# A change to a kernel

A Trainium2 kernel in raw Bass. Each change is traced through the code before it is run; then its result is given, and at the end why.

## The kernel

This version passes the check below. Parts that the changes do not touch are left out, as marked.

~~~python
from contextlib import ExitStack
import concourse.bass as bass
from concourse import mybir
F32 = mybir.dt.float32
BF16 = mybir.dt.bfloat16
FP8 = mybir.dt.float8e4
ALU = mybir.AluOpType
ACT = mybir.ActivationFunctionType
AX = mybir.AxisListType.X
P = 128
BATCH, L, D = 4, 512, 512
DC = 256
NS = 16
RANK = 16
TAPS = 4
F = 2048
# ... lines 17 to 23 stand in the diff
WCH = 2048
NW = D * F // P // WCH
LN_EPS, RMS_EPS, Q_EPS = 1e-5, 1e-6, 1e-5
MAGIC = 1.5 * 2.0 ** 23
CH = 2
NCH = NS // CH
POOLED = (1, 3)
OWN = [n for n in range(NS) if n // CH not in POOLED]
# ... lines 32 to 36 left out
DPARTS = -(-FK // DK)
HR = FK // 4
NB = 4
# ... lines 40 to 48 stand in the diff
    f_bn f_rr f_nm f_xn f_xs f_e f_xm f_xqp f_xqT f_gu f_t f_up f_a f_h f_sq f_mh f_rh f_hs f_hm
    f_hqp f_hqT f_dn f_o""".split()
def past(eng, sem, value):
    if value > 0:
        eng.wait_ge(sem, value)
# ... lines 54 to 61 stand in the diff
        def sb(name, shape, dt=F32):
            return stack.enter_context(nc.sbuf_tensor(name, shape, dt))
        def ps(name, shape, dt=F32):
            return stack.enter_context(nc.psum_tensor(name, shape, dt))
        dt_all = sb("dt_all", [P, UNITS, L])
        x1 = dt_all[:, :, :].rearrange("p s (t c) -> p s t c", t=NT)
        u_all = sb("u_all", [P, UNITS, L])
        u_in = [u_all[:, i, :] for i in range(2)]
        c_bc = [u_all[:, 2 + CH * j:2 + CH * j + CH, :] for j in range(NP)]
# ... lines 71 to 77 stand in the diff
        ones = sb("ones", [P, P])
        neg_half = sb("neg_half", [P, UNITS])
        neg_magic = sb("neg_magic", [P, 1])
# ... lines 81 to 87 stand in the diff
        w_mean = sb("w_mean", [P, 3])
        w_inv = sb("w_inv", [P, 3])
        k_gate = sb("k_gate", [P, 1])
        k_prod = sb("k_prod", [P, 1])
        k_out = sb("k_out", [P, 1])
# ... lines 93 to 99 stand in the diff
        szT = sb("szT", [P, NT * P])
        st_x = sb("st_x", [P, UNITS, 6])
        w_xp_sb = sb("w_xp_sb", [P, NT, NPROJ])
        w_cv = sb("w_cv", [P, NT, TAPS])
        b_cv = sb("b_cv", [P, NT])
        b_bc = sb("b_bc", [P, NS, L])
        area_f = sb("area_f", [P, NW * WCH])
        area_s = sb("area_s", [P, 10752])
        h_main = carve(area_f, 0, F)
        hqT = [carve(area_f, 2048 + 1024 * i, F // 2, BF16).rearrange("p (k t) -> p k t", t=P) for i in range(2)]
        xn = carve(area_f, 4608, D)
        xqT = [carve(area_f, 5120 + 256 * i, D // 2, BF16).rearrange("p (k t) -> p k t", t=P) for i in range(2)]
        o_buf = [carve(area_f, 5632 + D * i, D) for i in range(2)]
        st6 = carve(area_f, 6656, 6)
        mv = carve(area_f, 6664, 2)
        sm = carve(area_f, 6672, 32)
        sq_out = carve(area_f, 6704, F // 2, BF16)
        h_late = carve(area_s, 0, F)
        db = [carve(area_s, 1024 * i, 1024).rearrange("p (n l) -> p n l", n=CH) for i in range(NDB)]
        h_st = [carve(area_s, 4096 + L * i, L) for i in range(NH)]
        p_st = [carve(area_s, 5632 + L * i, L) for i in range(NH)]
        du = [carve(area_s, 7168 + L * i, L) for i in range(2)]
        du_skip = carve(area_s, 8192, L)
# ... lines 123 to 147 stand in the diff
            return wq_gu[:, c, :, m, :] if m < 2 else wq_dn[:, NT * c:NT * c + NT, :]
        def as_ternary(m, v):
            return v.rearrange("p (c f) -> p c f", f=GW if m < 2 else D)
        def raw(m, c):
            return stage[m][:, c * WCH:(c + 1) * WCH]
        abs_out = wq_dn[:, 0:2 * NT, :].rearrange("p k d -> p (k d)").bitcast(BF16)
        def gate_bank(c):
            return pG[(c + 1) % 2]
# ... lines 156 to 158 left out
            return x1[:, (t // NT) * NT:(t // NT) * NT + NT, t % NT, :]
        def col(i):
            return sm[:, i:i + 1]
# ... lines 162 to 169 stand in the diff
            def load_u(s):
                past(sp, S["s_du"], s - 1)
                past(sp, S["s_skip"], s - 1)
                sp.dma_start(u_in[s % 2], u_rows[s]).then_inc(S[f"d_u{s % 2}"], 16)
            def load_c(b):
                for j in range(NP):
                    past(sp, S["s_pmul"], (b * NT - 1) * NP + j + 1)
                    n = NS + CH * POOLED[j]
                    sp.dma_start(c_bc[j], bc_rows[b, n:n + CH, :].partition_broadcast(P)).then_inc(S[f"d_c{j}"], 16)
# ... lines 179 to 185 left out
            def load_b(b):
                for q in range(4):
                    past(sp, S["s_dbu"], (b * NT - 1) * NCH + 2 * q + 2)
                    sp.dma_start(b_bc[:, 4 * q:4 * q + 4, :], bc_rows[b, 4 * q:4 * q + 4, :].partition_broadcast(P)).then_inc(S[f"d_bbc{q}"], 16)
# ... lines 190 to 225 stand in the diff
            load_unit(2)
            load_u(2)
            sp.wait_ge(S["k_p3"], 2 * NW)
            sp.dma_start(stage[2].rearrange("p (k d) -> p k d", k=FK), w_down.rearrange("(k p) d -> p k d", p=P)).then_inc(S["c_g2"], 16)
# ... lines 230 to 239 left out
            for t in range(UNITS - 7, UNITS):
                store(t)
            sp.wait_ge(S["d_out0"], 16 * UNITS // 2)
# ... lines 243 to 292 stand in the diff
                    pe.wait_ge(S["s_ccur"], s + 1)
                past(pe, S["s_mul"], s * NO + m - 1)
                for k in range(NT):
                    mm = pe.transpose(pC[:, m % 2, k * P:(k + 1) * P], c_cur[:, k, n:n + 1].to_broadcast([P, P]), ident[:, :])
                mm.then_inc(S["s_cb"], 1)
            def y_part(src, first=False, last=False):
                for k in range(NT):
                    mm = pe.matmul(pY[:, k * P:(k + 1) * P], src[:, k * P:(k + 1) * P], ident[:, :], is_transpose=True,
                                   start=(first and k == 0), stop=(last and k == NT - 1), skip_group_check=True)
                return mm
# ... lines 303 to 308 left out
            def y_sum_pooled(s, j):
                pe.wait_ge(S["s_pmul"], s * NP + j + 1)
                for i in range(CH):
                    mm = y_part(hp[j][:, i, :])
                mm.then_inc(S["s_pytr"], 1)
            def z_transpose(s, done):
                pe.wait_ge(S["s_sz"], s + 1)
                past(pe, S["f_o"], done)
                for i, src in enumerate((zt, zn)):
                    for k in range(NT):
                        mm = pe.matmul(pT[:, k * P:(k + 1) * P], src[:, k * P:(k + 1) * P], ident[:, :], is_transpose=True,
                                       start=(i == 0 and k == 0), stop=(i == 1 and k == NT - 1), skip_group_check=True)
                mm.then_inc(S["s_szp"], 1)
            def xq_transpose(t, bank):
                pe.wait_ge(S["f_xm"], t + 1)
                for k in range(NT):
                    mm = pe.transpose(bank[:, k * P:(k + 1) * P], xn[:, k * P:(k + 1) * P], ident[:, :])
                mm.then_inc(S["f_xqp"], 1)
            def gate_up(t, c, shared):
# ... lines 328 to 332 left out
                for k in range(NT):
                    mm = pe.matmul(gate_bank(c)[:, :], xqT[t % 2][:, k, :], wq_gu[:, k, c, :, :].rearrange("p m f -> p (m f)"),
                                   start=(k == 0), stop=(k == NT - 1))
                mm.then_inc(S["f_gu"], 1)
            def hq_transpose(t, r, banks):
# ... lines 338 to 341 left out
                for k in range(4):
                    mm = pe.transpose(banks[r % len(banks)][:, k * P:(k + 1) * P], h_of(t)[:, (4 * r + k) * P:(4 * r + k + 1) * P], ident[:, :])
                mm.then_inc(S["f_hqp"], 1)
            def down(t, part, z_done):
# ... lines 346 to 349 left out
                for k in range(part * DK, min(part * DK + DK, FK)):
                    mm = pe.matmul(pT[:, :], hqT[t % 2][:, k, :], wq_dn[:, k, :], start=(k == 0), stop=(k == FK - 1))
                if part == DPARTS - 1:
                    mm.then_inc(S["f_dn"], 1)
            two = (pG[1], pG[0])
            for s in range(UNITS):
                t1, t2, t3 = s - NT, s - NT - 1, s - NT - 2
                for n in range(NS + 1):
# ... lines 358 to 365 left out
                    if n == NS - 1:
                        pe.wait_ge(S["s_skip"], s + 1)
                        y_part(du_skip).then_inc(S["s_skd"], 1)
# ... lines 369 to 372 left out
                    if t1 >= 0 and n == 5:
                        past(pe, S["f_a"], FC * t1)
                        xq_transpose(t1, pG[0])
# ... lines 376 to 384 left out
                    if s == 0 and n == 0:
                        w_total(1)
                    if s == 2 and n == 10:
                        w_total(2)
            def xq_late(t):
                pe.wait_ge(S["s_y"], UNITS)
                pe.wait_ge(S["f_xqT"], t)
                xq_transpose(t, pY[:, :])
# ... lines 393 to 402 left out
            for t in range(UNITS - NT + 1, UNITS + 2):
                for c in range(FC):
# ... lines 405 to 408 left out
                    if c == 6 and t + 1 < UNITS:
                        xq_late(t + 1)
                    if c >= 4 and t - 1 < UNITS:
# ... lines 412 to 439 stand in the diff
            gp.tensor_tensor(z_rstd[:, :], z_rstd[:, :], neg_half[:, :], ALU.pow).then_inc(S["k_zs"], 1)
            gp.wait_ge(S["k_zs"], 2)
# ... lines 442 to 449 stand in the diff
                gp.tensor_tensor(dt_all[:, s, :], szT[:, :], xr[s % 2], ALU.add).then_inc(S["s_x1"], 1)
            def z_gate(s):
                gp.wait_ge(S["s_zt"], s + 1)
                gp.tensor_tensor(zt[:, :], zt[:, :], zn[:, :], ALU.mult).then_inc(S["s_sz"], 1)
            def x_rstd(t):
                gp.wait_ge(S["f_bn"], 3 * t + 3)
                past(gp, S["f_xn"], t)
                gp.tensor_tensor(col(RR), col(VE), neg_half[:, 0:1], ALU.pow).then_inc(S["f_rr"], 1)
                gp.wait_ge(S["f_rr"], t + 1)
                gp.tensor_scalar(col(NMR), mv[:, 0:1], col(RR), -1.0, ALU.mult, ALU.mult).then_inc(S["f_nm"], 1)
            def h_rstd(t):
                gp.wait_ge(S["f_sq"], 2 * t + 2)
                past(gp, S["f_hs"], 4 * t)
                gp.tensor_tensor(col(RH), col(SS), neg_half[:, 0:1], ALU.pow).then_inc(S["f_rh"], 1)
# ... lines 464 to 469 stand in the diff
                gp.wait_ge(S["s_scan"], s * NS + CH * POOLED[j] + CH)
                gp.tensor_tensor(hp[j], hp[j], c_bc[j], ALU.mult).then_inc(S["s_pmul"], 1)
            def times_b(s, c):
# ... lines 473 to 476 left out
                past(gp, S["s_scan"], s * NS + CH * (c - NDB) + CH)
                gp.tensor_tensor(db[c % NDB], du[s % 2].rearrange("p (a l) -> p a l", a=1).to_broadcast([P, CH, L]),
                                 b_bc[:, CH * c:CH * c + CH, :], ALU.mult).then_inc(S["s_dbu"], 1)
            def times_up(t, c):
# ... lines 481 to 486 stand in the diff
                t1, t2 = s - NT, s - NT - 1
                for n in range(NS + 1):
# ... lines 489 to 520 left out
                    x_rstd(t + 1)
                h_rstd(t - 1)
# ... lines 523 to 595 stand in the diff
            act.wait_ge(S["k_zs"], 4)
            def w_scale(m, c):
                act.wait_ge(S["k_wm"], 3 * m + 3)
                act.wait_ge(S["k_ws"], m + 1)
                act.activation(raw(m, c), raw(m, c), ACT.Copy, scale=w_inv[:, m:m + 1], bias=MAGIC).then_inc(S["k_p1"], 1)
            def normalise(t):
                act.wait_ge(S["f_nm"], t + 1)
                past(act, S["f_xqp"], t)
                act.activation(xn.rearrange("p (a c) -> p a c", a=NT), tile_x1(t), ACT.Identity, scale=col(RR), bias=col(NMR)).then_inc(S["f_xn"], 1)
            def scale_x(t):
                act.wait_ge(S["f_xs"], 4 * t + 4)
                act.activation(xn, xn, ACT.Copy, scale=col(XS), bias=MAGIC).then_inc(S["f_xm"], 1)
# ... lines 608 to 611 left out
                act.activation(col(EC[t % 2]), col(R2), ACT.Square, scale=k_prod[:, :]).then_inc(S["f_e"], 1)
            def copy_xqT(t, bank):
                act.wait_ge(S["f_xqp"], t + 1)
                past(act, S["f_gu"], FC * (t - 1))
                act.activation(xqT[t % 2], bank.rearrange("p (k t) -> p k t", t=P), ACT.Copy, bias=-MAGIC).then_inc(S["f_xqT"], 1)
            def gate_tanh(t, c, with_up):
                act.wait_ge(S["f_gu"], FC * t + c + 1)
                past(act, S["f_h"], FC * t + c - NB + 1)
                act.activation(t_buf[c % NB], gate_bank(c)[:, 0:GW], ACT.Tanh, scale=col(CS[t % 2])).then_inc(S["f_t"], 1)
                if with_up:
                    act.activation(up_buf[c % NB], gate_bank(c)[:, GW:2 * GW], ACT.Copy).then_inc(S["f_up"], 1)
            def squares(t):
# ... lines 624 to 628 left out
                act.activation(col(SS), col(SS), ACT.Identity, bias=col(EC[t % 2])).then_inc(S["f_sq"], 1)
            def scale_h(t, r):
                act.wait_ge(S["f_hs"], 4 * t + 4)
                quarter = h_of(t)[:, 4 * r * P:(4 * r + 4) * P]
                act.activation(quarter, quarter, ACT.Copy, scale=col(FAC), bias=MAGIC).then_inc(S["f_hm"], 1)
            def copy_hqT(t, r, banks):
                act.wait_ge(S["f_hqp"], HR * t + r + 1)
                past(act, S["f_dn"], t - 1)
                act.activation(hqT[t % 2][:, 4 * r:4 * r + 4, :], banks[r % len(banks)].rearrange("p (k t) -> p k t", t=P),
                               ACT.Copy, bias=-MAGIC).then_inc(S["f_hqT"], 1)
            def exponential(s, n):
                past(act, S["s_scan"], s * NS + n - 1)
                act.activation(pA[:, n % 2, :], dt_all[:, s, :], ACT.Exp, scale=a_neg[:, s % NT, n:n + 1]).then_inc(S["s_exp"], 1)
            def z_norm(s):
                act.wait_ge(S[f"d_xz{s % 2}"], (s // 2) * 16 + 16)
                past(act, S["s_szp"], s)
                act.activation(zn[:, :], xz[s % 2], ACT.Identity, scale=z_rstd[:, s:s + 1], bias=z_nmr[:, s:s + 1]).then_inc(S["s_zn"], 1)
                act.wait_ge(S["s_zn"], s + 1)
                act.activation(zt[:, :], zn[:, :], ACT.Tanh, scale=0.5).then_inc(S["s_zt"], 1)
            def z_copy(s):
                act.wait_ge(S["s_szp"], s + 1)
                past(act, S["s_x1"], s)
                act.activation(szT[:, :], pT[:, :], ACT.Copy, scale=tgate[:, 0:1]).then_inc(S["s_szT"], 1)
# ... lines 652 to 664 stand in the diff
                    if n == 0 and t2 >= 0:
                        gate_tanh(t2, FC - 2, True)
# ... lines 667 to 677 left out
                    if n == 6 and t1 >= 0:
                        copy_xqT(t1, pG[0])
# ... lines 680 to 692 left out
                    if s == 0 and n >= 4 and n % 2 == 0 and n < 4 + 2 * NW:
                        w_scale(1, n // 2 - 2)
                    if s == 1 and n % 2 == 0 and n < 2 * NW:
                        w_sign(1, n // 2)
                    if s == 2 and n % 2 == 1 and n < 1 + 2 * NW:
                        if n == 1:
                            act.wait_ge(S["c_g2"], 16)
                        w_abs(2, n // 2)
                    if s == 3 and n % 2 == 0 and n < 2 * NW:
                        w_scale(2, n // 2)
                    if s == 3 and n % 2 == 0 and 8 <= n < 8 + 2 * NW:
# ... lines 704 to 712 left out
            copy_xqT(t, pY[:, :])
# ... lines 714 to 726 left out
            copy_xqT(t + 1, pY[:, :])
            for t in range(UNITS - NT + 1, UNITS + 1):
                squares(t - 1)
                for c in range(FC):
# ... lines 731 to 746 left out
                    if c == 7:
                        if t + 1 < UNITS:
                            copy_xqT(t + 1, pY[:, :])
                        copy_hqT(t - 1, 2, p_late)
                copy_hqT(t - 1, 3, p_late)
# ... lines 752 to 779 stand in the diff
                dve.tensor_reduce(mean, p_mean[m][:, 0:NW], AX, ALU.add).then_inc(S["k_wm"], 1)
                dve.wait_ge(S["k_wm"], 3 * m + 1)
                dve.tensor_scalar(mean, mean, 1.0 / (F * D), Q_EPS, ALU.mult, ALU.max).then_inc(S["k_wm"], 1)
# ... lines 783 to 785 left out
                if m == 1:
                    dve.tensor_scalar(k_gate[:, :], w_mean[:, 0:1], 0.5, None, ALU.mult).then_inc(S["k_a"], 1)
                    dve.tensor_scalar(k_prod[:, :], w_inv[:, 0:1], 2.0 * (F * RMS_EPS) ** 0.5, w_inv[:, 1:2],
# ... lines 789 to 833 stand in the diff
                dve.bn_stats(st6, tile_x1(t)).then_inc(S["f_bn"], 1)
                dve.wait_ge(S["f_bn"], 3 * t + 1)
                past(dve, S["f_nm"], t)
                dve.bn_aggr(mv, st6).then_inc(S["f_bn"], 1)
                dve.wait_ge(S["f_bn"], 3 * t + 2)
                dve.tensor_scalar(col(VE), mv[:, 1:2], 1.0 + RMS_EPS, RMS_EPS * LN_EPS, ALU.mult, ALU.add).then_inc(S["f_bn"], 1)
            def x_scales(t):
                m2 = col(M2)
                dve.wait_ge(S["f_xn"], t + 1)
                dve.tensor_reduce(m2, xn, AX, ALU.max, apply_absolute_value=True).then_inc(S["f_xs"], 1)
                dve.wait_ge(S["f_xs"], 4 * t + 1)
                dve.tensor_scalar(m2, m2, Q_EPS, 1.0 / 127.0, ALU.max, ALU.mult).then_inc(S["f_xs"], 1)
# ... lines 846 to 848 left out
                dve.tensor_scalar(col(CS[t % 2]), m2, k_gate[:, :], None, ALU.mult).then_inc(S["f_xs"], 1)
            def gated(t, c, with_up):
                dve.wait_ge(S["f_t" if with_up else "f_up"], (FC * t + c + 1) if with_up else up_count(t, c))
                dve.scalar_tensor_tensor(out=t_buf[c % NB], in0=t_buf[c % NB], scalar=1.0, in1=gate_bank(c)[:, 0:GW],
                                         op0=ALU.add, op1=ALU.mult).then_inc(S["f_a"], 1)
            def up_count(t, c):
                return FC * t + c + 1
            def times_up(t, c):
                dve.wait_ge(S["f_a"], FC * t + c + 1)
                dve.tensor_tensor(h_of(t)[:, c * GW:(c + 1) * GW], t_buf[c % NB], gate_bank(c)[:, GW:2 * GW], ALU.mult).then_inc(S["f_h"], 1)
            def h_max(t):
                dve.wait_ge(S["f_h"], FC * t + FC)
                dve.tensor_reduce(col(MH), h_of(t), AX, ALU.max, apply_absolute_value=True).then_inc(S["f_mh"], 1)
            def h_scales(t):
                dve.wait_ge(S["f_rh"], t + 1)
                dve.wait_ge(S["f_mh"], t + 1)
                dve.tensor_scalar(col(M3), col(MH), col(RH), Q_EPS / ROOT_F, ALU.mult, ALU.max).then_inc(S["f_hs"], 1)
                dve.wait_ge(S["f_hs"], 4 * t + 1)
                dve.reciprocal(col(REC2), col(M3)).then_inc(S["f_hs"], 1)
                dve.tensor_scalar(col(OSC[t % 2]), col(M3), k_out[:, :], None, ALU.mult).then_inc(S["f_hs"], 1)
                dve.wait_ge(S["f_hs"], 4 * t + 3)
                dve.tensor_scalar(col(FAC), col(REC2), 127.0, col(RH), ALU.mult, ALU.mult).then_inc(S["f_hs"], 1)
            def output(t):
                dve.wait_ge(S["f_dn"], t + 1)
                past(dve, S[f"d_out{t % 2}"], (t // 2) * 16)
                dve.scalar_tensor_tensor(out=o_buf[t % 2].rearrange("p (a c) -> p a c", a=NT),
                                         in0=pT[:, :].rearrange("p (a c) -> p a c", a=NT), scalar=col(OSC[t % 2]),
                                         in1=tile_x1(t), op0=ALU.mult, op1=ALU.add).then_inc(S["f_o"], 1)
            def scan(s, n):
                dve.wait_ge(S["s_exp"], s * NS + n + 1)
# ... lines 879 to 888 left out
                dve.tensor_tensor_scan(h, pA[:, n % 2, :], db[(n // CH) % NDB][:, n % CH, :], 0.0, ALU.mult, ALU.add).then_inc(S["s_scan"], 1)
            def times_c(s, n):
                m = OWN.index(n)
                dve.wait_ge(S["s_scan"], s * NS + n + 1)
                dve.wait_ge(S["s_cb"], s * NO + m + 1)
                past(dve, S["s_ytr"], s * NO + m - NH + 1)
                dve.tensor_tensor(p_st[m % NH], h_st[m % NH], pC[:, m % 2, :], ALU.mult).then_inc(S["s_mul"], 1)
            def gated_y(s):
                dve.wait_ge(S["s_ytr"], NO * (s + 1))
                dve.wait_ge(S["s_szT"], s + 1)
                dve.tensor_tensor(szT[:, :], pY[:, :], szT[:, :], ALU.mult).then_inc(S["s_y"], 1)
            for s in range(UNITS):
                t1, t2, t3 = s - NT, s - NT - 1, s - NT - 2
                for n in range(NS + 1):
                    if n < NS:
# ... lines 904 to 959 left out
_OUT = (BATCH, L, D)
def kernel(**inputs):
# ... lines 962 to 967 left out
    arrays = {
        "x": a["x"],
        "ctxT": a["ctx_1024"].transpose(0, 2, 1),
# ... lines 971 to 987 left out
    bc_rows = nc.dram_tensor("bc_rows", (BATCH, 2 * NS, L), F32, kind="Internal").ap()
# ... lines 989 to 993 left out
~~~

## The check

Each version is built for the chip and then run in the instruction-level simulator with its race detector on. The run must end, and the outputs must be finite and agree with the reference within bounds. A version can fail by a data race, a semaphore race, a deadlock, NaN or inf, wrong values, a read of memory that it has not written, or a refusal by the build. The simulator fills memory that was never written with NaN and refuses most reads of bytes that still belong to an earlier tile. The race detector takes semaphore waits and drains, with what follows from them, as order. Queue order serves between TensorE's matmuls and transposes, except in the row-tile case below; on another engine it does not order a compute instruction's write after an earlier compute instruction's read, whatever the distance. It also counts as data races, when nothing orders them, two engines on one PSUM bank and 32-partition quadrant, reads included; two matmuls from different row tiles of one tiling mode into one bank and quadrant; and two Pool instructions in which different Q7 cores both read or both write the same 16 partitions, the cores being counted from each operand's start partition. A wait on an engine's compute instruction covers its earlier compute instructions. Most reads of SBUF or PSUM bytes last written under another tensor's name are refused, padding included.

## Change 1, to the kernel above

~~~diff
--- before.py
+++ after.py
@@ -17,7 +17,8 @@
 NT = D // P
 UNITS = BATCH * NT
 KC = DC // P
-NPROJ = RANK + 2 * NS
+NPROJ = 64
+BROW = 32
 GW = 256
 FC = F // GW
 FK = F // P
@@ -40,9 +41,8 @@
 VE, RR, NMR, M2, XS, R2, SS, RH, M3, REC2, FAC, MH = range(12)
 CS, EC, OSC = (14, 15), (16, 17), (18, 19)
 ROOT_F = F ** 0.5
-SEMAPHORES = """c_small c_ctx0 c_ctx c_x c_w c_bst c_ust c_g0 c_g1 c_g2
-    k_const k_acc k_tap k_conv k_th k_u k_px k_xdp k_xd k_tr k_xdT k_v k_av k_e k_ln k_d1 k_mx k_c k_dt
-    k_st k_zs k_a
+SEMAPHORES = """c_a c_small c_ctx0 c_ctx1 c_ctx2 c_ctx3 c_x c_w c_bst c_ust c_g0 c_g1 c_g2
+    k_const k_acc k_lag2 k_tap k_conv k_u k_px k_xp k_rows k_tr k_xdT k_v k_dt k_st k_zs k_a
     k_abs k_abv k_ws k_wm k_p1 k_p3
     d_xz0 d_xz1 d_xr0 d_xr1 d_bbc0 d_bbc1 d_bbc2 d_bbc3 d_c0 d_c1 d_u0 d_u1 d_out0 d_out1
     s_ccur s_exp s_dbu s_scan s_mul s_pmul s_pytr s_cb s_ytr s_du s_skip s_skd s_zn s_zt s_sz s_szp s_szT s_y s_x1
@@ -54,8 +54,6 @@
 def carve(area, at, cols, dt=F32):
     v = area[:, at:at + cols]
     return v if dt == F32 else v.bitcast(dt)
-def before(m, c):
-    return NW * m + c - NW // 2 if m else min(c, NW // 2)
 def build(nc, x, ctxT, g_x, g_f, w_in, w_conv, b_conv, w_xp, w_dt, b_dt, a_log, d_skip, w_gate, w_up, w_down,
           bc_rows, u_rows, out):
     with ExitStack() as stack:
@@ -71,7 +69,7 @@
         hp = [u_all[:, 2 + CH * (NP + j):2 + CH * (NP + j) + CH, :] for j in range(NP)]
         t_buf = [u_all[:, 10 + i // 2, GW * (i % 2):GW * (i % 2) + GW] for i in range(NB)]
         up_buf = [u_all[:, 12 + i // 2, GW * (i % 2):GW * (i % 2) + GW] for i in range(NB)]
-        row_scale = sb("row_scale", [P, 1])
+        one_row = sb("one_row", [P, 1])
         wq_gu = sb("wq_gu", [P, NT, FC, 2, GW], FP8)
         wq_dn = sb("wq_dn", [P, FK, D], FP8)
         ident = sb("ident", [P, P])
@@ -81,7 +79,6 @@
         a_raw = sb("a_raw", [P, NT, NS])
         a_neg = sb("a_neg", [P, NT, NS])
         d_raw = sb("d_raw", [P, NT])
-        d_half = sb("d_half", [P, NT])
         g_raw = sb("g_raw", [P, 2])
         tgate = sb("tgate", [P, 2])
         w_sum = sb("w_sum", [P, 3 * NW])
@@ -93,7 +90,7 @@
         z_mv = sb("z_mv", [P, UNITS, 2])
         z_rstd = sb("z_rstd", [P, UNITS])
         z_nmr = sb("z_nmr", [P, UNITS])
-        xdT = sb("xdT", [P, BATCH, NT, NPROJ])
+        xdT = sb("xdT", [P, BATCH, NT, 2 * NS])
         c_cur = sb("c_cur", [P, NT, NS])
         zn = sb("zn", [P, L])
         zt = sb("zt", [P, L])
@@ -123,25 +120,21 @@
         xz = [carve(area_s, 8704 + L * i, L) for i in range(2)]
         xr = [carve(area_s, 9728 + L * i, L) for i in range(2)]
         stage = [b_bc[:, :, :].rearrange("p n l -> p (n l)"), area_f[:, :], area_f[:, :]]
-        ctx_sb = carve(area_s, 0, 4096).rearrange("p (k b l) -> p k b l", k=KC, b=BATCH)
-        xc = [carve(area_s, 4096 + L * i, L) for i in range(NT)]
-        xb = [carve(area_s, 8704 + L * i, L) for i in range(NT)]
-        th = [zn[:, :], zt[:, :], szT[:, :], carve(area_s, 7680, L)]
+        ctx_sb = carve(area_s, 0, 4096).rearrange("p (b k l) -> p b k l", b=BATCH, k=KC)
+        xc = [carve(area_s, 4096 + L * i, L) for i in range(4)] + [zn[:, :]]
         w_in_sb = carve(area_s, 6144, 1024).rearrange("p (k e) -> p k e", k=KC)
-        w_dt_sb = carve(area_s, 7168, 512)
-        xd = carve(area_s, 7680, 512)
-        dtl = carve(area_s, 8192, 512)
-        l_buf = [carve(area_s, L * i, L) for i in range(NT)]
-        d_buf = [carve(area_s, L * (NT + i), L) for i in range(NT)]
+        xb = [carve(area_s, 8704 + L * i, L) for i in range(4)] + [carve(area_s, 7168, L)]
+        w_dt_sb = carve(area_s, 8192, L)
+        rows = [zt[:, :], szT[:, :]]
         pA = ps("pA", [P, 2, 512])
         pC = ps("pC", [P, 2, 512])
         pY = ps("pY", [P, 512])
         pG = [ps("pG0", [P, 512]), ps("pG1", [P, 512])]
         pT = ps("pT", [P, 512])
         px = [pA[:, 0, :], pA[:, 1, :], pC[:, 0, :], pC[:, 1, :]]
-        pv = [pG[0][:, :], pG[1][:, :], pA[:, 0, :], pA[:, 1, :]]
+        pv = [pG[i % 2][:, :] for i in range(2 * NT)] + px + [pG[0][:, :], pG[1][:, :], px[0], px[1]]
         p_late = px
-        p_mean = (pC[:, 0, :], pG[1][:, :], pG[0][:, :])
+        p_mean = (pY[:, 2 * P:], pG[1][:, :], pG[0][:, :])
         S = {n: stack.enter_context(nc.semaphore(n)) for n in SEMAPHORES}
         block = stack.enter_context(nc.Block())
         def ternary(m, c):
@@ -162,8 +155,8 @@
         @block.sync
         def _(sp):
             def store_bc(b):
-                sp.wait_ge(S["k_xd"], 2 * b + 2)
-                sp.dma_start(bc_rows[b], xd[RANK:NPROJ, :]).then_inc(S["c_bst"], 16)
+                sp.wait_ge(S["k_rows"], b + 1)
+                sp.dma_start(bc_rows[b], rows[b % 2][BROW:NPROJ, :]).then_inc(S["c_bst"], 16)
             def store_u(b):
                 sp.wait_ge(S["k_u"], NT * b + NT)
                 sp.dma_start(u_rows[NT * b:NT * b + NT].rearrange("s p l -> p s l"), u_all[:, NT * b:NT * b + NT, :]).then_inc(S["c_ust"], 16)
@@ -190,36 +183,44 @@
             def store(t):
                 sp.wait_ge(S["f_o"], t + 1)
                 sp.dma_start(out[t // NT, (t % NT) * P:(t % NT + 1) * P, :], o_buf[t % 2]).then_inc(S[f"d_out{t % 2}"], 16)
-            for b in range(BATCH):
-                sp.dma_start(ctx_sb[:, :, b, :], ctxT[b].rearrange("(k p) l -> p k l", p=P)).then_inc(S["c_ctx" if b else "c_ctx0"], 16)
-                if b == 0:
-                    sp.dma_start(w_in_sb, w_in.rearrange("(k p) e -> p k e", p=P)).then_inc(S["c_small"], 16)
-                    sp.dma_start(w_cv[:, :, :], w_conv).then_inc(S["c_small"], 16)
-                    sp.dma_start(b_cv[:, :], b_conv).then_inc(S["c_small"], 16)
-            sp.dma_start(stage[0].rearrange("p (k f) -> p k f", k=NT), w_gate.rearrange("(k p) f -> p k f", p=P)).then_inc(S["c_g0"], 16)
-            sp.dma_start(w_xp_sb[:, :, :], w_xp.rearrange("(t p) n -> p t n", p=P)).then_inc(S["c_w"], 16)
+            def load_ctx(b):
+                sp.dma_start(ctx_sb[:, b, :, :], ctxT[b].rearrange("(k p) l -> p k l", p=P)).then_inc(S[f"c_ctx{b}"], 16)
+            load_ctx(0)
+            sp.dma_start(w_in_sb, w_in.rearrange("(k p) e -> p k e", p=P)).then_inc(S["c_small"], 16)
+            sp.dma_start(w_cv[:, :, :], w_conv).then_inc(S["c_small"], 16)
+            sp.dma_start(b_cv[:, :], b_conv).then_inc(S["c_small"], 16)
+            sp.dma_start(a_raw[:, :, :], a_log).then_inc(S["c_a"], 16)
+            load_ctx(1)
+            load_ctx(2)
+            sp.wait_ge(S["k_const"], 1)
+            sp.dma_start(w_xp_sb[:, :, 0:RANK], w_xp[:, 0:RANK].rearrange("(t p) n -> p t n", p=P)).then_inc(S["c_w"], 16)
+            sp.dma_start(w_xp_sb[:, :, BROW:NPROJ], w_xp[:, RANK:RANK + 2 * NS].rearrange("(t p) n -> p t n", p=P)).then_inc(S["c_w"], 16)
             sp.dma_start(w_dt_sb[0:RANK, :], w_dt).then_inc(S["c_w"], 16)
             sp.dma_start(w_dt_sb[RANK:RANK + 1, :], b_dt.rearrange("(a n) -> a n", a=1)).then_inc(S["c_w"], 16)
-            sp.dma_start(a_raw[:, :, :], a_log).then_inc(S["c_w"], 16)
             sp.dma_start(d_raw[:, :], d_skip).then_inc(S["c_w"], 16)
             sp.dma_start(g_raw[:, 0:1], g_x.rearrange("(a n) -> a n", a=1).partition_broadcast(P)).then_inc(S["c_w"], 16)
             sp.dma_start(g_raw[:, 1:2], g_f.rearrange("(a n) -> a n", a=1).partition_broadcast(P)).then_inc(S["c_w"], 16)
+            load_ctx(3)
+            sp.dma_start(stage[0].rearrange("p (k f) -> p k f", k=NT), w_gate.rearrange("(k p) f -> p k f", p=P)).then_inc(S["c_g0"], 16)
             sp.dma_start(dt_all[:, :, :], x.rearrange("b (t p) f -> p (b t) f", p=P)).then_inc(S["c_x"], 16)
             sp.dma_start(stage[1].rearrange("p (k f) -> p k f", k=NT), w_up.rearrange("(k p) f -> p k f", p=P)).then_inc(S["c_g1"], 16)
-            for b in range(BATCH):
-                store_u(b)
+            store_u(0)
             store_bc(0)
+            store_u(1)
+            store_bc(1)
+            store_u(2)
+            store_bc(2)
+            store_u(3)
+            sp.wait_ge(S["k_p3"], NW)
             sp.wait_ge(S["c_bst"], 16)
-            sp.wait_ge(S["k_p3"], NW)
             load_b(0)
-            sp.wait_ge(S["k_u"], UNITS)
+            sp.wait_ge(S["k_conv"], UNITS)
             load_unit(0)
             load_unit(1)
-            for b in range(1, BATCH):
-                store_bc(b)
+            store_bc(3)
             sp.wait_ge(S["c_bst"], 16 * BATCH)
             sp.wait_ge(S["c_ust"], 16 * BATCH)
-            sp.wait_ge(S["k_xdp"], BATCH)
+            sp.wait_ge(S["k_xp"], BATCH)
             load_u(0)
             load_u(1)
             load_c(0)
@@ -243,50 +244,73 @@
             sp.wait_ge(S["d_out1"], 16 * UNITS // 2)
         @block.tensor
         def _(pe):
-            def project(b):
-                for t in range(NT):
-                    past(pe, S["k_tap"], 4 * (2 * b + t // 2) - 4)
-                    for k in range(KC):
-                        mm = pe.matmul(px[t], w_in_sb[:, k, t * P:(t + 1) * P], ctx_sb[:, k, b, :], start=(k == 0), stop=(k == KC - 1))
-                    mm.then_inc(S["k_px"], 1)
+            def project(i):
+                b, t = i // NT, i % NT
+                if t == 0:
+                    pe.wait_ge(S[f"c_ctx{b}"], 16)
+                past(pe, S["k_tap"], i - 3)
+                for k in range(KC):
+                    mm = pe.matmul(px[i % 4], w_in_sb[:, k, t * P:(t + 1) * P], ctx_sb[:, b, k, :], start=(k == 0), stop=(k == KC - 1))
+                mm.then_inc(S["k_px"], 1)
             def w_total(m):
-                pe.wait_ge(S["k_abs"], before(m, NW))
-                pe.wait_ge(S["k_abv"], NW // 2)
+                if m < 2:
+                    pe.wait_ge(S["k_abv"], NW * m + NW)
+                else:
+                    pe.wait_ge(S["k_abs"], NW)
                 pe.matmul(p_mean[m][:, 0:NW], ones[:, :], w_sum[:, NW * m:NW * m + NW], start=True, stop=True).then_inc(S["k_ws"], 1)
             def x_proj(b):
                 pe.wait_ge(S["k_u"], NT * b + NT)
+                past(pe, S["k_rows"], b)
+                for k in range(NT):
+                    mm = pe.matmul(pT[0:NPROJ, :], w_xp_sb[:, k, :], u_all[:, b * NT + k, :], start=(k == 0), stop=(k == NT - 1))
+                mm.then_inc(S["k_xp"], 1)
+            def rows_transpose(b):
+                pe.wait_ge(S["k_rows"], b + 1)
                 past(pe, S["k_xdT"], b)
                 for t in range(NT):
-                    for k in range(NT):
-                        mm = pe.matmul(pT[:, t * NPROJ:(t + 1) * NPROJ], u_all[:, b * NT + k, t * P:(t + 1) * P], w_xp_sb[:, k, :],
-                                       start=(k == 0), stop=(k == NT - 1))
-                mm.then_inc(S["k_xdp"], 1)
-            pe.wait_ge(S["k_const"], 5)
+                    mm = pe.transpose(pY[:, 2 * NS * t:2 * NS * (t + 1)], rows[b % 2][BROW:NPROJ, t * P:(t + 1) * P], ident[BROW:NPROJ, BROW:NPROJ])
+                mm.then_inc(S["k_tr"], 1)
+            def dt_proj(i):
+                b, t = i // NT, i % NT
+                pe.wait_ge(S["k_rows"], b + 1)
+                if i < 2 * NT:
+                    past(pe, S["k_dt"], i - 1)
+                elif i < 3 * NT:
+                    pe.wait_ge(S["k_tap"], NT + i + 1)
+                else:
+                    pe.wait_ge(S["k_dt"], 2 * NT if t < 2 else 2 * NT + t - 1)
+                pe.matmul(pv[i], w_dt_sb[0:RANK + 1, t * P:(t + 1) * P], rows[b % 2][0:RANK + 1, :], start=True, stop=True).then_inc(S["k_v"], 1)
             pe.wait_ge(S["c_small"], 48)
-            pe.wait_ge(S["c_ctx0"], 16)
-            project(0)
-            pe.wait_ge(S["c_ctx"], 16 * (BATCH - 1))
-            for b in range(1, BATCH):
-                project(b)
+            for i in range(2 * NT):
+                project(i)
+            pe.wait_ge(S["k_const"], 7)
             pe.wait_ge(S["c_w"], 7 * 16)
             x_proj(0)
-            for b in range(BATCH):
-                pe.wait_ge(S["k_xdT"], b + 1)
-                past(pe, S["k_xd"], 2 * b)
-                for t in range(NT):
-                    mm = pe.transpose(pY[0:NPROJ, t * P:(t + 1) * P], xdT[:, b, t, :], ident[:, :])
-                mm.then_inc(S["k_tr"], 1)
-                if b == 0:
-                    pe.wait_ge(S["k_u"], UNITS)
-                    w_total(0)
-                if b + 1 < BATCH:
-                    x_proj(b + 1)
-                pe.wait_ge(S["k_xd"], 2 * b + 2)
-                for t in range(NT):
-                    past(pe, S["k_mx"], b * NT + t - 3)
-                    pe.matmul(pv[t], w_dt_sb[0:RANK + 1, t * P:(t + 1) * P], dtl[0:RANK + 1, :], start=True, stop=True).then_inc(S["k_v"], 1)
+            project(8)
+            project(9)
+            rows_transpose(0)
+            project(10)
+            project(11)
+            x_proj(1)
+            dt_proj(0)
+            dt_proj(1)
+            rows_transpose(1)
+            w_total(0)
+            x_proj(2)
+            project(12)
+            for j in range(1, NT):
+                dt_proj(2 * j)
+                dt_proj(2 * j + 1)
+                project(12 + j)
+            rows_transpose(2)
+            for t in range(NT):
+                dt_proj(2 * NT + t)
+            x_proj(3)
+            for t in range(NT):
+                dt_proj(3 * NT + t)
+            rows_transpose(3)
             pe.wait_ge(S["k_dt"], UNITS)
-            pe.wait_ge(S["c_bst"], 16 * BATCH)
+            pe.wait_ge(S["k_xdT"], BATCH)
             def c_bcast(s, n):
                 m = OWN.index(n)
                 if m == 0:
@@ -412,28 +436,22 @@
                         hq_transpose(t - 1, c - 4, p_late)
         @block.gpsimd
         def _(gp):
+            gp.memset(w_xp_sb[:, :, :], 0.0).then_inc(S["k_const"], 1)
             gp.memset(ident[:, :], 0.0).then_inc(S["k_const"], 1)
+            gp.memset(one_row[:, :], 0.0).then_inc(S["k_const"], 1)
+            gp.memset(neg_magic[:, :], -MAGIC).then_inc(S["k_const"], 1)
             gp.memset(ones[:, :], 1.0).then_inc(S["k_const"], 1)
-            gp.memset(neg_half[:, :], -0.5).then_inc(S["k_const"], 1)
-            gp.wait_ge(S["k_const"], 3)
+            gp.wait_ge(S["k_const"], 5)
             gp.affine_select(out=ident[:, :], in_=ident[:, :], compare_op=ALU.not_equal, fill=1.0, base=0,
                              pattern=[[-1, P]], channel_multiplier=1).then_inc(S["k_const"], 1)
-            gp.memset(dtl[0:32, :], 1.0).then_inc(S["k_const"], 1)
-            gp.memset(neg_magic[:, :], -MAGIC).then_inc(S["k_const"], 1)
-            gp.memset(row_scale[:, :], 1.0).then_inc(S["k_const"], 1)
-            gp.wait_ge(S["k_const"], 7)
-            gp.affine_select(out=row_scale[:, :], in_=row_scale[:, :], compare_op=ALU.is_ge, fill=0.5, base=-RANK - NS,
+            gp.affine_select(out=one_row[:, :], in_=one_row[:, :], compare_op=ALU.not_equal, fill=1.0, base=-RANK,
                              pattern=[[0, 1]], channel_multiplier=1).then_inc(S["k_const"], 1)
-            for b in range(BATCH):
-                for t in range(NT):
-                    gp.wait_ge(S["k_tap"], 4 * (2 * b + t // 2) + 3 + t % 2)
-                    gp.wait_ge(S["k_acc"], 2 * (b * NT + t) + 2)
-                    gp.tensor_tensor(xc[t][:, 1:L], xc[t][:, 1:L], xb[t][:, 1:L], ALU.add).then_inc(S["k_conv"], 1)
-            for b in range(BATCH):
-                for t in range(NT):
-                    i = b * NT + t
-                    gp.wait_ge(S["k_d1"], i + 1)
-                    gp.tensor_tensor(d_buf[t], dt_all[:, i, :], d_buf[t], ALU.subtract).then_inc(S["k_c"], 1)
+            gp.memset(neg_half[:, :], -0.5).then_inc(S["k_const"], 1)
+            gp.wait_ge(S["k_const"], 8)
+            for i in range(UNITS):
+                gp.wait_ge(S["k_tap"], i + 1)
+                gp.wait_ge(S["k_acc"], 2 * i + 2)
+                gp.tensor_tensor(xc[i % 5][:, 1:L], xc[i % 5][:, 1:L], xb[i % 5][:, 1:L], ALU.add).then_inc(S["k_conv"], 1)
             gp.wait_ge(S["k_st"], 2 * UNITS)
             gp.tensor_scalar(z_rstd[:, :], z_mv[:, :, 1], LN_EPS, None, ALU.add).then_inc(S["k_zs"], 1)
             gp.wait_ge(S["k_zs"], 1)
@@ -442,8 +460,6 @@
             gp.tensor_tensor(z_nmr[:, :], z_mv[:, :, 0], z_rstd[:, :], ALU.mult).then_inc(S["k_zs"], 1)
             gp.wait_ge(S["k_zs"], 3)
             gp.tensor_scalar(z_nmr[:, :], z_nmr[:, :], -1.0, None, ALU.mult).then_inc(S["k_zs"], 1)
-            gp.wait_ge(S["k_dt"], UNITS)
-            gp.wait_ge(S["c_bst"], 16 * BATCH)
             def residual(s):
                 gp.wait_ge(S["s_y"], s + 1)
                 gp.wait_ge(S[f"d_xr{s % 2}"], (s // 2) * 16 + 16)
@@ -464,6 +480,7 @@
             def dt_u(s):
                 gp.wait_ge(S[f"d_u{s % 2}"], (s // 2) * 16 + 16)
                 past(gp, S["s_dbu"], s * NCH - NCH)
+                gp.wait_ge(S["k_dt"], 1 if s == 0 else UNITS)
                 gp.tensor_tensor(du[s % 2], dt_all[:, s, :], u_in[s % 2], ALU.mult).then_inc(S["s_du"], 1)
             def times_c(s, j):
                 gp.wait_ge(S[f"d_c{j}"], (s // NT) * 16 + 16)
@@ -481,6 +498,7 @@
                 gp.wait_ge(S["f_a"], FC * t + c + 1)
                 gp.tensor_tensor(h_of(t)[:, c * GW:(c + 1) * GW], t_buf[c % NB], up_buf[c % NB], ALU.mult).then_inc(S["f_h"], 1)
             dt_u(0)
+            gp.wait_ge(S["k_px"], UNITS)
             for c in range(NDB):
                 times_b(0, c)
             for s in range(UNITS):
@@ -523,73 +541,72 @@
         @block.scalar
         def _(act):
             def w_abs(m, c):
-                past(act, S["k_abs"], before(m, c))
+                past(act, S["k_abs"], c)
                 act.activation(abs_out, raw(m, c), ACT.Abs, accum_out=w_sum[:, NW * m + c:NW * m + c + 1], saturate=False).then_inc(S["k_abs"], 1)
             def w_sign(m, c):
                 act.wait_ge(S["k_p1"], NW * m + c + 1)
                 act.activation(ternary(m, c), as_ternary(m, raw(m, c)), ACT.Sign, bias=neg_magic[:, :], saturate=False).then_inc(S["k_p3"], 1)
-            def conv_starts(b, q):
-                for t in (2 * q, 2 * q + 1):
-                    i = b * NT + t
-                    act.wait_ge(S["k_px"], i + 1)
-                    past(act, S["k_u"], i - 3)
-                    act.activation(xc[t], px[t], ACT.Identity, scale=w_cv[:, t, TAPS - 1:TAPS], bias=b_cv[:, t:t + 1]).then_inc(S["k_acc"], 1)
-                    act.activation(xb[t][:, 1:L], px[t][:, 0:L - 1], ACT.Copy, scale=w_cv[:, t, TAPS - 2:TAPS - 1]).then_inc(S["k_acc"], 1)
-            def silu_tanhs(b, q):
-                for t in (2 * q, 2 * q + 1):
-                    act.wait_ge(S["k_conv"], b * NT + t + 1)
-                    act.activation(th[t], xc[t], ACT.Silu).then_inc(S["k_th"], 1)
+            def conv_start(i):
+                t = i % NT
+                act.wait_ge(S["k_px"], i + 1)
+                past(act, S["k_u"], i - 4)
+                act.activation(xc[i % 5], px[i % 4], ACT.Identity, scale=w_cv[:, t, TAPS - 1:TAPS], bias=b_cv[:, t:t + 1]).then_inc(S["k_acc"], 1)
+                act.activation(xb[i % 5][:, 1:L], px[i % 4][:, 0:L - 1], ACT.Copy, scale=w_cv[:, t, TAPS - 2:TAPS - 1]).then_inc(S["k_acc"], 1)
+            def silu(i):
+                act.wait_ge(S["k_conv"], i + 1)
+                act.activation(u_all[:, i, :], xc[i % 5], ACT.Silu).then_inc(S["k_u"], 1)
+            def rows_out(b):
+                act.wait_ge(S["k_xp"], b + 1)
+                if b >= 2:
+                    act.wait_ge(S["c_bst"], 16 * (b - 1))
+                    act.wait_ge(S["k_v"], NT * (b - 1))
+                    act.wait_ge(S["k_tr"], b - 1)
+                act.activation(rows[b % 2][0:NPROJ, :], pT[0:NPROJ, :], ACT.Identity, bias=one_row[0:NPROJ, :]).then_inc(S["k_rows"], 1)
+            def softplus(i):
+                act.wait_ge(S["k_v"], i + 1)
+                act.wait_ge(S["k_st"], i + 1)
+                act.activation(dt_all[:, i, :], pv[i], ACT.Softplus).then_inc(S["k_dt"], 1)
+            act.wait_ge(S["c_a"], 16)
+            act.activation(a_raw[:, :, :], a_raw[:, :, :], ACT.Exp).then_inc(S["k_a"], 1)
             act.wait_ge(S["c_small"], 48)
-            for b in range(BATCH):
-                conv_starts(b, 0)
-                if b:
-                    silu_tanhs(b - 1, 1)
-                conv_starts(b, 1)
-                silu_tanhs(b, 0)
-            silu_tanhs(BATCH - 1, 1)
-            def proj_out(b):
-                act.wait_ge(S["k_xdp"], b + 1)
-                act.activation(xdT[:, b, :, :].rearrange("p t n -> p (t n)"), pT[:, 0:NT * NPROJ], ACT.Copy, scale=0.5).then_inc(S["k_xdT"], 1)
-            def rows_out(b):
-                act.wait_ge(S["k_tr"], b + 1)
-                past(act, S["c_bst"], 16 * b)
-                past(act, S["k_v"], NT * b)
-                act.activation(dtl[0:RANK, :], pY[0:RANK, :], ACT.Copy).then_inc(S["k_xd"], 1)
-                act.activation(xd[0:NPROJ, :], pY[0:NPROJ, :], ACT.Copy, scale=row_scale[0:NPROJ, :]).then_inc(S["k_xd"], 1)
-            proj_out(0)
+            for i in range(0, 2 * NT, 2):
+                conv_start(i)
+                conv_start(i + 1)
+                if i:
+                    silu(i - 2)
+                    silu(i - 1)
             act.wait_ge(S["k_const"], 8)
-            act.wait_ge(S["c_g0"], 16)
-            w_abs(0, 0)
-            act.wait_ge(S["k_u"], UNITS)
             rows_out(0)
-            w_abs(0, 1)
+            conv_start(8)
+            conv_start(9)
+            silu(6)
+            silu(7)
             act.wait_ge(S["c_w"], 7 * 16)
-            act.activation(a_raw[:, :, :], a_raw[:, :, :], ACT.Exp).then_inc(S["k_a"], 1)
             act.activation(tgate[:, :], g_raw[:, :], ACT.Tanh).then_inc(S["k_a"], 1)
+            conv_start(10)
+            conv_start(11)
+            silu(8)
+            silu(9)
+            rows_out(1)
+            silu(10)
+            silu(11)
+            softplus(0)
+            softplus(1)
+            conv_start(12)
+            rows_out(2)
+            for j in range(1, NT):
+                softplus(2 * j)
+                softplus(2 * j + 1)
+                conv_start(12 + j)
+            for t in range(NT):
+                silu(3 * NT + t)
             for c in range(NW):
                 w_sign(0, c)
-            act.wait_ge(S["c_g1"], 16)
-            for b in range(BATCH):
-                if b + 1 < BATCH:
-                    proj_out(b + 1)
-                act.wait_ge(S["k_st"], NT * b + NT)
-                for t in range(NT + 1):
-                    i = b * NT + t
-                    if t < NT:
-                        act.wait_ge(S["k_v"], i + 1)
-                        act.activation(dt_all[:, i, :], pv[t], ACT.Abs).then_inc(S["k_av"], 1)
-                    if t >= 1:
-                        act.wait_ge(S["k_av"], i)
-                        act.activation(dt_all[:, i - 1, :], dt_all[:, i - 1, :], ACT.Exp, scale=-1.0).then_inc(S["k_e"], 1)
-                if b + 1 < BATCH:
-                    rows_out(b + 1)
-                for t in range(NT):
-                    i = b * NT + t
-                    act.wait_ge(S["k_e"], i + 1)
-                    past(act, S["k_dt"], i - 3)
-                    act.activation(l_buf[t], dt_all[:, i, :], ACT.Softplus).then_inc(S["k_ln"], 1)
-                w_abs(1, b)
-            act.wait_ge(S["k_dt"], UNITS)
+            for t in range(NT):
+                softplus(2 * NT + t)
+            rows_out(3)
+            for t in range(NT):
+                softplus(3 * NT + t)
             act.wait_ge(S["c_bst"], 16 * BATCH)
             act.wait_ge(S["k_xdT"], BATCH)
             act.wait_ge(S["k_a"], 3)
@@ -652,13 +669,13 @@
             def skip(s):
                 act.wait_ge(S[f"d_u{s % 2}"], (s // 2) * 16 + 16)
                 past(act, S["s_skd"], s)
-                act.activation(du_skip, u_in[s % 2], ACT.Copy, scale=d_half[:, s % NT:s % NT + 1]).then_inc(S["s_skip"], 1)
+                act.activation(du_skip, u_in[s % 2], ACT.Copy, scale=d_raw[:, s % NT:s % NT + 1]).then_inc(S["s_skip"], 1)
             two = (pG[1], pG[0])
             for s in range(UNITS):
                 t1, t2 = s - NT, s - NT - 1
                 exponential(s, 0)
                 past(act, S["s_cb"], s * NO)
-                act.activation(c_cur[:, :, :], xdT[:, s // NT, :, RANK + NS:NPROJ], ACT.Copy).then_inc(S["s_ccur"], 1)
+                act.activation(c_cur[:, :, :], xdT[:, s // NT, :, NS:2 * NS], ACT.Copy).then_inc(S["s_ccur"], 1)
                 for n in range(NS):
                     if n + 1 < NS:
                         exponential(s, n + 1)
@@ -752,28 +769,28 @@
         @block.vector
         def _(dve):
             dve.wait_ge(S["c_small"], 48)
-            def taps(b, q):
-                for lag in (2, 3):
-                    for t in (2 * q, 2 * q + 1):
-                        if lag == 2:
-                            dve.wait_ge(S["k_acc"], 2 * (b * NT + t) + 2)
-                        else:
-                            dve.wait_ge(S["k_tap"], 4 * (2 * b + q) + 1 + t % 2)
-                        v = xb[t][:, lag:L]
-                        dve.scalar_tensor_tensor(out=v, in0=px[t][:, 0:L - lag], scalar=w_cv[:, t, TAPS - 1 - lag:TAPS - lag],
-                                                 in1=v, op0=ALU.mult, op1=ALU.add).then_inc(S["k_tap"], 1)
-            def silus(b, q):
-                for t in (2 * q, 2 * q + 1):
-                    i = b * NT + t
-                    dve.wait_ge(S["k_th"], i + 1)
-                    dve.scalar_tensor_tensor(out=u_all[:, i, :], in0=th[t], scalar=1.0, in1=xc[t], op0=ALU.add, op1=ALU.mult).then_inc(S["k_u"], 1)
-            for b in range(BATCH):
-                taps(b, 0)
-                if b:
-                    silus(b - 1, 1)
-                taps(b, 1)
-                silus(b, 0)
-            silus(BATCH - 1, 1)
+            def lag(i, far):
+                t = i % NT
+                if far == 2:
+                    dve.wait_ge(S["k_acc"], 2 * i + 2)
+                else:
+                    dve.wait_ge(S["k_lag2"], i + 1)
+                v = xb[i % 5][:, far:L]
+                dve.scalar_tensor_tensor(out=v, in0=px[i % 4][:, 0:L - far], scalar=w_cv[:, t, TAPS - 1 - far:TAPS - far],
+                                         in1=v, op0=ALU.mult, op1=ALU.add).then_inc(S["k_lag2" if far == 2 else "k_tap"], 1)
+            def taps(i):
+                for far in (2, 3):
+                    lag(i, far)
+                    lag(i + 1, far)
+            def w_abs(m, c):
+                dve.wait_ge(S[f"c_g{m}"], 16)
+                dve.tensor_reduce(w_sum[:, NW * m + c:NW * m + c + 1], raw(m, c), AX, ALU.add, apply_absolute_value=True).then_inc(S["k_abv"], 1)
+            def x_stats(i):
+                dve.wait_ge(S["c_x"], 16)
+                dve.bn_stats(st_x[:, i, :], dt_all[:, i, :]).then_inc(S["k_st"], 1)
+            def rows_copy(b):
+                dve.wait_ge(S["k_tr"], b + 1)
+                dve.tensor_copy(xdT[:, b, :, :].rearrange("p t n -> p (t n)"), pY[:, 0:2 * NS * NT]).then_inc(S["k_xdT"], 1)
             def w_means(m):
                 mean, inv = w_mean[:, m:m + 1], w_inv[:, m:m + 1]
                 dve.wait_ge(S["k_ws"], m + 1)
@@ -789,45 +806,41 @@
                                       ALU.mult, ALU.mult).then_inc(S["k_a"], 1)
                 if m == 2:
                     dve.tensor_scalar(k_out[:, :], w_mean[:, 2:3], ROOT_F / 127.0, tgate[:, 1:2], ALU.mult, ALU.mult).then_inc(S["k_a"], 1)
-            def x_stats(b):
-                for t in range(NT):
-                    dve.bn_stats(st_x[:, b * NT + t, :], dt_all[:, b * NT + t, :]).then_inc(S["k_st"], 1)
-            dve.wait_ge(S["c_g0"], 16)
-            for c in range(NW // 2, NW):
-                dve.tensor_reduce(w_sum[:, c:c + 1], raw(0, c), AX, ALU.add, apply_absolute_value=True).then_inc(S["k_abv"], 1)
+            for i in range(0, 2 * NT, 2):
+                taps(i)
+            dve.wait_ge(S["k_a"], 1)
+            dve.tensor_scalar(a_neg[:, :, :], a_raw[:, :, :], -1.0, None, ALU.mult)
+            w_abs(0, 0)
+            w_abs(0, 1)
+            taps(8)
+            w_abs(0, 2)
+            w_abs(0, 3)
+            rows_copy(0)
+            taps(10)
             w_means(0)
-            dve.wait_ge(S["c_x"], 16)
-            x_stats(0)
+            for i in range(2 * NT):
+                x_stats(i)
+            rows_copy(1)
             dve.wait_ge(S["k_a"], 2)
-            dve.tensor_scalar(a_neg[:, :, :], a_raw[:, :, :], -1.0, None, ALU.mult)
-            dve.tensor_scalar(d_half[:, :], d_raw[:, :], 0.5, None, ALU.mult)
             dve.tensor_scalar(tgate[:, 0:1], tgate[:, 0:1], 0.5, None, ALU.mult).then_inc(S["k_a"], 1)
             for c in range(NW):
                 dve.wait_ge(S["k_wm"], 3)
                 dve.tensor_scalar(raw(0, c), raw(0, c), w_inv[:, 0:1], MAGIC, ALU.mult, ALU.add).then_inc(S["k_p1"], 1)
-            for b in range(BATCH):
-                if b + 1 < BATCH:
-                    x_stats(b + 1)
-                else:
-                    dve.wait_ge(S["k_st"], UNITS)
-                    for i in range(UNITS):
-                        dve.bn_aggr(z_mv[:, i, :], st_x[:, i, :]).then_inc(S["k_st"], 1)
-                for t in range(NT):
-                    i = b * NT + t
-                    dve.wait_ge(S["k_e"], i + 1)
-                    past(dve, S["k_dt"], i - 3)
-                    dve.tensor_scalar(d_buf[t], dt_all[:, i, :], 1.0, -1.0, ALU.add, ALU.add).then_inc(S["k_d1"], 1)
-                for t in range(NT):
-                    i = b * NT + t
-                    dve.wait_ge(S["k_ln"], i + 1)
-                    dve.scalar_tensor_tensor(out=l_buf[t], in0=pv[t], scalar=0.0, in1=l_buf[t], op0=ALU.max, op1=ALU.add).then_inc(S["k_mx"], 1)
-                for t in range(NT):
-                    i = b * NT + t
-                    dve.wait_ge(S["k_mx"], i + 1)
-                    dve.wait_ge(S["k_c"], i + 1)
-                    dve.tensor_tensor(dt_all[:, i, :], l_buf[t], d_buf[t], ALU.add).then_inc(S["k_dt"], 1)
+            for t in range(NT):
+                lag(3 * NT + t, 2)
+                x_stats(2 * NT + 2 * t)
+                lag(3 * NT + t, 3)
+                x_stats(2 * NT + 2 * t + 1)
+            dve.wait_ge(S["k_st"], UNITS)
+            for i in range(UNITS):
+                dve.bn_aggr(z_mv[:, i, :], st_x[:, i, :]).then_inc(S["k_st"], 1)
+            rows_copy(2)
+            for c in range(NW):
+                w_abs(1, c)
+            rows_copy(3)
+            dve.wait_ge(S["c_ust"], 16 * BATCH)
+            dve.wait_ge(S["k_xp"], BATCH)
             dve.wait_ge(S["k_dt"], UNITS)
-            dve.wait_ge(S["c_bst"], 16 * BATCH)
             dve.wait_ge(S["k_a"], 3)
             def stats(t):
                 dve.wait_ge(S["s_x1"], (t // NT) * NT + NT)
~~~

### Trace

1. Hunks in order.
   - Constants: `NPROJ = 64`, `BROW = 32`.
   - Semaphores: `c_ctx1..3`, `c_a`, `k_lag2`, `k_xp`, `k_rows` added; `k_xdp`, `k_xd` and others removed.
   - Buffers: `one_row`, smaller `xdT`, five `xc`/`xb`, `rows` = `zt`/`szT`, new `pv`, `p_mean[0]` in `pY`.
   - SP: per-batch context loads, split `w_xp` load, new order of `store_u`/`store_bc`, later `wait_ge(S["c_bst"], 16)`.
   - PE: rolling `project`, `x_proj` to `pT[0:64]`, `rows_transpose`, `dt_proj(i)`.
   - Pool: memset of `w_xp_sb`, `one_row` select, one `k_conv` loop, `k_dt` wait in `dt_u`, `k_px` wait.
   - ACT: `conv_start`, `silu`, `rows_out` with `c_bst` waits, one `Softplus`.
   - DVE: `lag`, `w_abs`, `x_stats`, `rows_copy`.

2. Layout in `area_s`, in fp32 columns. `ctx_sb` 0-4096, `xc[0..3]` 4096-6144, `w_in_sb` 6144-7168, `xb[4]` 7168-7680, `w_dt_sb` 8192-8704, `xb[0..3]` 8704-10752. Nothing overlaps during setup. `db` lies over `ctx_sb`, and the Pool wait `k_px >= UNITS` covers the last context read. `du[0]` lies over `xb[4]`, whose last reader is Pool's own add; `load_u(0)` also follows `k_conv >= 16` on SP.

3. New operands. Who writes `w_xp_sb` columns 16-31? Pool's memset, and SP waits `k_const >= 1` before its two loads. Row 16 of `pT` is therefore 0, and `one_row` is 1 only at partition 16, so `rows` row 16 is 1 and meets the `b_dt` row of `w_dt_sb`. Pool's eight increments match ACT's `k_const >= 8`; PE's 7 includes `ident`. Transposing `rows[..][32:64, 128 cols]` with `ident[32:64, 32:64]` gives 128 by 32, four of them filling 128 columns of `pY`. The operand partitions start alike, at 32.

4. Convolution ring. `conv_start(8)` waits `k_u >= 4`, so `silu(3)`, the last reader of slot 3 (8 % 5), is done. ACT has issued silus 0-5 before it. `project(8)` waits `k_tap >= 5`, meaning the taps of unit 4 on `px[0]` are finished, and those follow ACT's reads through `k_acc`. `project(15)` waits 12, the taps of unit 11 on `px[3]`. The ring holds.

5. Can `pY` collide? `rows_transpose(1)` waits `k_xdT >= 1`. `w_total(0)` writes columns 256 on after that. `w_means(0)` waits `k_ws >= 1`, and `rows_copy(1)` comes after it on DVE. `rows_transpose(2)` waits `k_xdT >= 2`, which covers both DVE reads. `w_total`'s bank-wide bit clearing harms nothing, since no accumulation is open there.

6. `pv` banks. `dt_proj(2)` waits `k_dt >= 1`, freeing `pG[0]`; `dt_proj(8)` waits `k_tap >= 13`, freeing `px[0]` from unit 12; `dt_proj(12)` and `(13)` wait `k_dt >= 8`, `(14)` waits 9 and `(15)` waits 10. Each matches the previous reader of its bank.

7. Does the setup deadlock? PE reaches `rows_transpose(0)` after `project(9)`; `rows_out(0)` needs `k_xp` 1, which needs `k_u >= 4`, already issued. ACT's `rows_out(2)` needs `k_v >= 4`: `dt_proj(2)` and `(3)` need only `softplus(0)` and `(1)`, which precede it, and `project(12)` needs `k_tap >= 9`. It also needs `k_xp >= 3`, from `x_proj(2)` with `k_u >= 12`, issued before. `rows_out(3)` needs `c_bst >= 32`, and SP issues three stores before the later `k_p3` wait. `softplus(8)` needs `k_st >= 9`, after `lag(12, 2)`, whose `conv_start(12)` precedes it. No cycle appears.

8. `c_bst`. The removed code waited `past(act, S["c_bst"], 16 * b)` inside `rows_out(b)`, and SP issued only `store_bc(0)` before `wait_ge(S["c_bst"], 16)`. Each store was thus complete before the next one's rows existed. The new text is:
   `if b >= 2: act.wait_ge(S["c_bst"], 16 * (b - 1))`.
   `rows_out(1)` waits only `k_xp >= 2`, writes `rows[1]` and raises `k_rows` to 2. SP then passes `sp.wait_ge(S["k_rows"], b + 1)` for b = 1 and issues `store_bc(1)` without any wait for `store_bc(0)`.

9. Is the value 16 tied to store 0? Between the two stores SP has `store_u(1)`, which waits `k_u >= 8`; `k_u` comes from ACT and carries nothing from `c_bst`. `x_proj(1)` waits `k_rows >= 1`, also free of `c_bst`. So both stores may be in flight, each adding 16 in pieces to one semaphore. `rows_out(2)` waits 16 and then overwrites `rows[0]`, the source of store 0. Store 1's increments, or a mix, can meet that wait. The Trainium skill's DMA page says DMA completion is not FIFO per issuing engine and that two in-flight DMAs sharing a semaphore can let the wait pass early; it asks for one semaphore per in-flight slot.

10. The same occurs further on. `rows_out(3)` waits 32 while store 2 may be in flight, and SP waits 16 before `load_b(0)` after issuing stores 0, 1 and 2. Does `k_p3 >= NW` help? `w_sign(0, ..)` follows `rows_out(2)` on ACT, whose own wait is the ambiguous one, so it orders nothing more. By contrast `c_ust`, `c_w` and `c_small` are waited on only at their full totals, and the contexts got one semaphore each.

11. Other places. `g_raw`, `d_raw` and `w_dt_sb` sit behind `c_w >= 112`: two `w_xp` loads, two for `w_dt`, one for `d_raw`, two for `g_raw`, seven in all. `a_raw` sits behind `c_a`. `w_total(1)` waits `k_abv >= 8`, four per matrix.

12. Forecast: arithmetic, space and progress appear sound. The fault met first is the partial wait on `c_bst` at `rows_out(2)`, with two unordered stores counting on it. It is present on every schedule as missing order. The accompanying overwrite of `rows[0]` is a data hazard that follows from it, so a semaphore race is the likelier report.

Verdict before the run: it fails with a semaphore race (chance of passing: 12 in 100).

### Result

The version failed with a semaphore race.

~~~text
SemaphoreRace: Activation (I-5423) waits for semaphore $108 c_bst >= 16, which can be met by SP (I-74) (incremented it to 16) and also by SP (I-78) (incremented it to 32): on hardware the wait may pass after either.
~~~

## Trying a fix

Steps 8 and 9 found this fault: Activation's I-5423 is `rows_out(2)` waiting `c_bst >= 16`; SP's I-74 and I-78 are `store_bc(0)` and `store_bc(1)`, taking `c_bst` to 16 and 32 with no order between them. Step 10's partial waits share it.

~~~diff
--- before.py
+++ after.py
@@ -42,5 +42,5 @@
 CS, EC, OSC = (14, 15), (16, 17), (18, 19)
 ROOT_F = F ** 0.5
-SEMAPHORES = """c_a c_small c_ctx0 c_ctx1 c_ctx2 c_ctx3 c_x c_w c_bst c_ust c_g0 c_g1 c_g2
+SEMAPHORES = """c_a c_small c_ctx0 c_ctx1 c_ctx2 c_ctx3 c_x c_w c_bst0 c_bst1 c_bst2 c_bst3 c_ust c_g0 c_g1 c_g2
     k_const k_acc k_lag2 k_tap k_conv k_u k_px k_xp k_rows k_tr k_xdT k_v k_dt k_st k_zs k_a
     k_abs k_abv k_ws k_wm k_p1 k_p3
@@ -157,5 +157,5 @@
             def store_bc(b):
                 sp.wait_ge(S["k_rows"], b + 1)
-                sp.dma_start(bc_rows[b], rows[b % 2][BROW:NPROJ, :]).then_inc(S["c_bst"], 16)
+                sp.dma_start(bc_rows[b], rows[b % 2][BROW:NPROJ, :]).then_inc(S[f"c_bst{b}"], 16)
             def store_u(b):
                 sp.wait_ge(S["k_u"], NT * b + NT)
@@ -213,5 +213,5 @@
             store_u(3)
             sp.wait_ge(S["k_p3"], NW)
-            sp.wait_ge(S["c_bst"], 16)
+            sp.wait_ge(S["c_bst0"], 16)
             load_b(0)
             sp.wait_ge(S["k_conv"], UNITS)
@@ -219,5 +219,6 @@
             load_unit(1)
             store_bc(3)
-            sp.wait_ge(S["c_bst"], 16 * BATCH)
+            for b in range(BATCH):
+                sp.wait_ge(S[f"c_bst{b}"], 16)
             sp.wait_ge(S["c_ust"], 16 * BATCH)
             sp.wait_ge(S["k_xp"], BATCH)
@@ -559,5 +560,5 @@
                 act.wait_ge(S["k_xp"], b + 1)
                 if b >= 2:
-                    act.wait_ge(S["c_bst"], 16 * (b - 1))
+                    act.wait_ge(S[f"c_bst{b - 2}"], 16)
                     act.wait_ge(S["k_v"], NT * (b - 1))
                     act.wait_ge(S["k_tr"], b - 1)
@@ -608,5 +609,6 @@
             for t in range(NT):
                 softplus(3 * NT + t)
-            act.wait_ge(S["c_bst"], 16 * BATCH)
+            for b in range(BATCH):
+                act.wait_ge(S[f"c_bst{b}"], 16)
             act.wait_ge(S["k_xdT"], BATCH)
             act.wait_ge(S["k_a"], 3)
~~~

Each `c_bst` semaphore now has one store and only waits for its full 16, so no other increment can meet them. `rows_out(2)` and `rows_out(3)` wait for stores 0 and 1, the last DMA reads of their buffers. All four stores are issued before the final waits, and the change removed more semaphores than this adds. The risks are a left-out line that still names `c_bst`, and a second fault hidden in the reordered setup. Chance of passing: 84 in 100.

The patched version failed with a data race.

~~~text
RaceCondition: Single-core race (core 0)
WRITE(pA) without proper synchronization with prior op READ(pA) which is Activation instruction #73, but this WRITE is only synchronized with Activation instructions through #70.
Prior Instruction I-5499 : ACT Activation wait:S[k_st]>=15 out=[dt.float32@dt_all_set+7168:[[8192, 128], [1, 512]]] in=[dt.float32@pA_set:[[1024, 128], [1, 512]], 0, 1, 0] func=ActivationFunctionType.Softplus  update:S[k_dt]++1
Current Instruction I-5510 : ACT Activation wait:S[k_zs]>=4 out=[dt.float32@pA_set:[[1024, 128], [1, 512]]] in=[dt.float32@dt_all_set:[[8192, 128], [1, 512]], 0, dt.float32@a_neg_set:[[64, 128], [1, 1]], 0] func=ActivationFunctionType.Exp  update:S[s_exp]++1
~~~

### A second try, on top of the first

The first fault is gone, and another that it hid now shows. I-5499 is `softplus(14)`: its output offset 7168 is 14 * 512, it waits `k_st >= 15`, and `pv[14]` is `px[0]`, which is `pA[:, 0, :]`. I-5510 is `exponential(0, 0)`, which overwrites that half of `pA`. Both run on Activation, and queue order does not order a write after an earlier read. The closest order comes back through `k_xdT >= 4`: `rows_copy(3)` follows `rows_transpose(3)`, which follows `rows_out(3)`. That is #70, three instructions before `softplus(14)`, #73. The change removed `act.wait_ge(S["k_dt"], UNITS)`. `softplus(15)` on `pA[:, 1, :]` is exposed to `exponential(0, 1)` in the same way. A repair has to wait for all 16 `k_dt` increments before the first exponential; restoring that one line covers both banks.

~~~diff
--- before.py
+++ after.py
@@ -611,4 +611,5 @@
             for b in range(BATCH):
                 act.wait_ge(S[f"c_bst{b}"], 16)
+            act.wait_ge(S["k_dt"], UNITS)
             act.wait_ge(S["k_xdT"], BATCH)
             act.wait_ge(S["k_a"], 3)
~~~

Only `softplus` raises `k_dt`, 16 times, and all of these calls precede the restored wait, so it can be met and covers both `pA` reads. PE and DVE already wait for the same total, which covers `pC` and `pG`. On Pool, `du[0]` over `xb[4]` is covered through SP's `k_conv` wait. The count adds no deadlock. What remains is another same-engine reuse, or a hazard in a left-out line, that this race hid. Chance of passing: 83 in 100.

The patched version passed the check.

The runs bear out both faults: the semaphore race went with the first try and the data race with the second. The patch cures both, lets two stores be in flight, and restores one wait that the change had removed. The second try's text is stricter than the fault asks: before `exponential(0, 0)` 15 increments of `k_dt` would do for `softplus(14)`, and the 16th is needed only before `exponential(0, 1)`. The one restored wait covers both. No hunk of the first try was tested alone, the patched version was not run on a chip, and the printed code shows no other place to mend.

## Why change 1 failed

By the Trainium skill's DMA page, DMAs do not complete in FIFO order per issuing engine, so two in flight on one semaphore may fill a partial count. The old `16 * b` wait kept one store in flight.

By the checker's rule, queue order outside TensorE does not order a compute instruction's write after an earlier compute instruction's read; the removed ACT `k_dt` wait did.

A chip could be harmed by the first: `rows[0]` overwritten, or `bc_rows[0]` loaded, before store 0 finishes.

The trace in hindsight. The trace's forecast was right. Steps 8 and 9 decided it, by the real cause. The recount agrees: waits of 16 and 32 in `rows_out(2)` and `rows_out(3)`, 7 loads on `c_w`, `k_const` 8, `pv` waits 8, 8, 9, 10. Step 10's other ambiguous waits follow from the same lines, and the patched version has none of them. The trace missed the removed ACT wait on `k_dt`: step 6 checked when PE may rewrite the `pv` banks, not when ACT's own `exponential` rewrites `pA`. The run of the first try showed that gap. The pass supports the closures of steps 2 to 7 in the simulator only.

To carry over. When a change double-buffers the source of DMA stores, check that no partial wait on their shared semaphore can be filled by the newer store. When a setup block is rewritten, list every removed wait and what it ordered on its own engine too.
